# A change to a kernel

A Trainium2 kernel in raw Bass. Each change is traced through the code before it is run; then its result is given, and at the end why.

## The inputs

From the reference program:

~~~python
kernel_name = 'mk_gnn_resnorm_d2_gnn_r32_7a3b46'
~~~

The reference program's inputs, by name, type and shape:

~~~text
x: float32 [50000, 256]
src: int32 [25000]
dst: int32 [25000]
edge_attr_256: float32 [25000, 256]
L0_gnn_W_conv: float32 [4, 256, 256]
L0_gnn_b_conv: float32 [4, 256]
L0_gnn_W_edge: float32 [4, 256, 256]
L0_gnn_b_edge: float32 [4, 256]
L0_gnn_gamma: float32 [4, 256]
L0_gnn_beta: float32 [4, 256]
L1_gnn_W: float32 [256, 256]
L1_gnn_M: float32 [256, 256]
~~~

## The kernel

This version passes the check below. Parts that the changes do not touch are left out, as marked.

~~~python
from contextlib import ExitStack
import concourse.bass as bass
from concourse import mybir
ALU = mybir.AluOpType
ACT = mybir.ActivationFunctionType
F32 = mybir.dt.float32
I32 = mybir.dt.int32
U8 = mybir.dt.uint8
P = 128
D = 256
H = D // P
QUAD = 4
SLOTS = 4
N = 50000
E = 25000
LAYERS = 4
EPS = 1e-5
CHUNKS = -(-E // P)
EP = CHUNKS * P
EGROUPS = CHUNKS // QUAD
CH = CHUNKS // 2
NGROUPS = -(-N // (P * QUAD))
# ... lines 23 to 31 left out
def over_groups(eng, first, last, step):
    g = first
    while g < last and (g < SLOTS or g % SLOTS):
        step(*place(g))
        g += 1
    rounds = (last - g) // SLOTS
    if rounds > 0:
        with eng.Fori(g // SLOTS, g // SLOTS + rounds) as k:
            for q in range(SLOTS):
                step(k, q)
        g += SLOTS * rounds
    while g < last:
        step(*place(g))
        g += 1
def place(g):
    return g // SLOTS, g % SLOTS
def ahead(k, q, by=1):
    turn, q = (q + by) // SLOTS, (q + by) % SLOTS
    return (k + turn if turn > 0 else k - -turn if turn < 0 else k), q
def behind(k, q, by=1):
    return ahead(k, q, -by)
def number(k, q):
    return SLOTS * k + q, q % 2, SLOTS // 2 * k + q // 2
def starts(k, q, groups):
    return isinstance(k, int) and SLOTS * k + q < groups
def wait(eng, sem, value):
    if not isinstance(value, int) or value > 0:
        eng.wait_ge(sem, value)
def wait_alone(eng, sem, value, passed):
    wait(eng, sem, value)
    if not isinstance(value, int):
        eng.sem_inc(passed, 1)
def gnn_kernel(nc, x, src, dst, edge, w_conv, b_conv, w_edge, b_edge, gamma, beta, l1_w, l1_m, out):
    ctx = ExitStack()
    with ctx:
        def sb(name, shape, dt=F32):
            return ctx.enter_context(nc.sbuf_tensor(name, shape, dt))
        def sem(name):
            return ctx.enter_context(nc.semaphore(name))
        def slots(name, n=2):
            return [sem(f"{name}{i}") for i in range(n)]
        nodes = nc.dram_tensor("nodes", [NP, D], F32).ap()
        sums = nc.dram_tensor("sums", [SUMS, D], F32).ap()
        edge_t = nc.dram_tensor("edge_t", [EGROUPS, P, H * QUAD * P], F32).ap()
# ... lines 76 to 81 left out
        edge_v = edge.rearrange("(c p) f -> p c f", p=P)
# ... lines 83 to 90 left out
        be = sb("be", [P, LAYERS, H])
# ... lines 92 to 94 left out
        ident = sb("ident", [P, P])
# ... lines 96 to 115 left out
        stats = sb("stats", [P, H, NGROUPS, 6])
        mv = sb("mv", [P, H, 2])
        rstd = sb("rstd", [P, H])
        scale = sb("scale", [P, H])
        shift = sb("shift", [P, H])
        tmp = sb("tmp", [P, H])
        diag = sb("diag", [P, H, P])
        scale_row = sb("scale_row", [P, D])
# ... lines 124 to 130 stand in the diff
        mid = sb("mid", [P, 2, QUAD, D])
        res = sb("res", [P, 2, QUAD, D])
        drow = sb("drow", [P, 2, QUAD * P], I32)
        same = sb("same", [P, 2, QUAD, P])
        same_all = sb("same_all", [P, CHUNKS, P], U8)
        ln_stats = sb("ln_stats", [P, 2, QUAD, 6])
        ln_mv = sb("ln_mv", [P, 2, QUAD, 2])
        ln_std = sb("ln_std", [P, 2, QUAD])
# ... lines 139 to 151 stand in the diff
        raw_loaded = sem("raw_loaded")
        const_made = sem("const_made")
        prep = sem("prep")
        prep_pe = sem("prep_pe")
        links_made = sem("links_made")
        tables_stored = sem("tables_stored")
        stage_copied = sem("stage_copied")
        row_idx_loaded = sem("row_idx_loaded")
# ... lines 160 to 166 stand in the diff
        got_scaled = sem("got_scaled")
        msg_summed = sem("msg_summed")
        msg_made = sem("msg_made")
        e_turned = sem("e_turned")
        e_turned_out = sem("e_turned_out")
        e_product = sem("e_product")
        e_updated = sem("e_updated")
        sums_made = sem("sums_made")
        sums_out = sem("sums_out")
        sums_stored, e_stored = map(slots, ("sums_stored", "e_stored"))
# ... lines 177 to 182 left out
        rows_loaded, dn_got = slots("rows_loaded", SLOTS), slots("dn_got", SLOTS)
        nodes_stored, x_loaded = slots("nodes_stored"), slots("x_loaded")
# ... lines 185 to 190 left out
        back = sem("back")
        rows_out = sem("rows_out")
        ln = sem("ln")
        bn = sem("bn")
        bn_row = sem("bn_row")
# ... lines 196 to 201 stand in the diff
        steps = sem("row_steps")
        NS = (EGROUPS + 1) // 2, EGROUPS // 2
        ND = NGROUPS // 2
        NS4 = [len(range(q, EGROUPS, SLOTS)) for q in range(SLOTS)]
        ND4 = [len(range(q, NGROUPS, SLOTS)) for q in range(SLOTS)]
        SPARSE = LAYERS + 2
        LAST = LAYERS
        FINAL = LAYERS + 1
        BN_STEPS = 6
        LN_STEPS = 4
        def ln_read(d, k, q, ago=0):
            return LN_STEPS * (NGROUPS * (d - LAST) + SLOTS * k + q - ago) + 2
        block = ctx.enter_context(nc.Block())
        @block.sync
        def _(sp):
# ... lines 217 to 223 left out
            for to, of in ((bc, b_conv), (be, b_edge), (gam, gamma), (bet, beta)):
                sp.dma_start(to[:, :, :], of).then_inc(loaded, 16)
            sp.wait_ge(const_made, 4)
            sp.dma_start(row_of_v, zero_rows[:, :]).then_inc(tables_stored, 16)
            sp.dma_start(sums[ZERO:ZERO + P, :], res[:, 0, 0, :]).then_inc(tables_stored, 16)
            sp.wait_ge(tables_stored, 32)
            def sparse_load(s, k, q):
                g, p, i = number(k, q)
                u, v = NS[p] * s + i, NS4[q] * s + k
                if s == 0:
# ... lines 234 to 250 stand in the diff
                sp.dma_start(sums_v[:, bass.ds(g * QUAD, QUAD), :], res[:, p, :, :]).then_inc(sums_stored[p], 16)
                if s < LAYERS:
                    wait_alone(sp, e_updated, H * (EGROUPS * s + g + 1), sp_passed)
                    sp.dma_start(edge_t[bass.ds(g, 1), :, :].rearrange("o p f -> (o p) f"),
                                 tout[:, p, :, :].rearrange("p h j -> p (h j)")).then_inc(e_stored[p], 16)
            def dense_load(d, k, q):
                g, p, i = number(k, q)
                wait_alone(sp, turned, NGROUPS * d + g - SLOTS + 1, sp_passed)
                if d == FINAL:
                    wait_alone(sp, ln, ln_read(d, k, q, SLOTS), sp_passed)
                table = x_v if d == 0 else nodes_v
                sp.dma_start(rows[:, q, :, :], table[:, bass.ds(g * QUAD, QUAD), :]).then_inc(rows_loaded[q], 16)
            def input_load(k, q):
                g, p, i = number(k, q)
                wait_alone(sp, ln, ln_read(LAST, k, q, 2), sp_passed)
                sp.dma_start(ein[:, p, :].rearrange("p (t f) -> p t f", f=D),
                             x_v[:, bass.ds(g * QUAD, QUAD), :]).then_inc(x_loaded[p], 16)
            def dense_store(d, k, q):
                g, p, i = number(k, q)
                if d < LAST:
                    wait_alone(sp, rows_out, NGROUPS * d + g + 1, sp_passed)
                else:
                    wait_alone(sp, ln_out, NGROUPS * (d - LAST) + g + 1, sp_passed)
                table = out_v if d == FINAL else nodes_v
                sp.dma_start(table[:, bass.ds(g * QUAD, QUAD), :], res[:, p, :, :]).then_inc(nodes_stored[p], 16)
            for s in range(SPARSE):
                if s > 0:
# ... lines 278 to 291 stand in the diff
                sp.dma_start(run_last[:, :, :], edges[:, :, P - 1, :]).then_inc(runs_loaded, 16)
                sp.dma_start(run_first[:, :, :], edges[:, :, 0, :]).then_inc(runs_loaded, 16)
                if s > 0:
                    for p in range(2):
                        sp.wait_ge(nodes_stored[p], 16 * ND * s)
                else:
                    for p in range(2):
                        sp.wait_ge(rows_scattered[p], 16 * QUAD * NS[p])
                    sp.dma_start(row_idx[:, :], row_of_v).then_inc(row_idx_loaded, 16)
                for g in range(SLOTS - 1):
                    dense_load(s, *place(g))
# ... lines 303 to 318 left out
                for p in range(2):
                    sp.wait_ge(nodes_stored[p], 16 * ND * (s + 1))
        @block.gpsimd
        def _(pool):
            nc.gpsimd.memset(ones[:, :], 1.0).then_inc(const_made, 1)
            nc.gpsimd.memset(res[:, 0, :, :], 0.0).then_inc(const_made, 1)
# ... lines 325 to 334 left out
            pool.wait_ge(prep, 10)
# ... lines 336 to 342 left out
            for s in range(SPARSE):
# ... lines 344 to 355 left out
                def sparse_step(k, q):
# ... lines 357 to 359 left out
                def sparse_gather(k, q):
# ... lines 361 to 363 left out
                    nc.gpsimd.tensor_copy(idx[:, q, :], src_i[:, bass.ds(g * QUAD, QUAD)]).then_inc(idx_staged, 1)
                    wait_alone(pool, idx_staged, (EGROUPS + NGROUPS) * s + g + 1, pool_passed)
                    if s < FINAL:
                        wait_alone(pool, msg_made, EGROUPS * s + g - SLOTS + 1, pool_passed)
                    else:
                        wait_alone(pool, seg_turned, g - SLOTS + 1, pool_passed)
                    for c in range(QUAD):
                        gather(x if s == 0 else nodes, idx[:, q, c:c + 1], got[:, q, c, :], sp_got[q])
                if s > 0:
                    for p in range(2):
                        pool.wait_ge(nodes_stored[p], 16 * ND * s)
                else:
                    pool.wait_ge(prep, 10)
# ... lines 377 to 381 left out
                for q in range(SLOTS):
                    pool.wait_ge(sp_got[q], 16 * QUAD * NS4[q] * (s + 1))
                def dense_gather(k, q):
# ... lines 385 to 387 left out
                    nc.gpsimd.tensor_copy(idx[:, q, :], row_idx[:, bass.ds(g * QUAD, QUAD)]).then_inc(idx_staged, 1)
                    wait_alone(pool, idx_staged, (EGROUPS + NGROUPS) * s + EGROUPS + g + 1, pool_passed)
                    if s < FINAL:
                        wait_alone(pool, turned, NGROUPS * s + g - SLOTS + 1, pool_passed)
                    else:
                        wait_alone(pool, ln, ln_read(s, k, q, SLOTS), pool_passed)
# ... lines 394 to 396 left out
                for p in range(2):
                    pool.wait_ge(sums_stored[p], 16 * NS[p] * (s + 1))
                pool.wait_ge(runs_stored, 16 * (s + 1))
                over_groups(pool, 0, NGROUPS, dense_gather)
                for q in range(SLOTS):
                    pool.wait_ge(dn_got[q], 16 * QUAD * ND4[q] * (s + 1))
        @block.tensor
        def _(pe):
            pe.wait_ge(prep, 1)
            pe.wait_ge(const_made, 8)
            for i, ps in enumerate((ps_in, ps_agg, ps_out)):
                for h in range(2):
                    last = nc.tensor.transpose(ps[:, 0, h * CH:(h + 1) * CH], rawf[:, i, h, :], ident[0:CH, 0:CH])
            last.then_inc(prep_pe, 1)
            pe.wait_ge(prep, 2)
            nc.tensor.matmul(ps_back[:, 0, 0:CHUNKS], sel_last[:, :], dcol[:, :], start=True, stop=True)
            nc.tensor.matmul(ps_back[:, 1, 0:CHUNKS], sel_first[:, :], dcol[:, :], start=True,
                             stop=True).then_inc(prep_pe, 1)
            pe.wait_ge(loaded, 16 * 8)
            def sparse(s):
                def turn_edges(k, q):
# ... lines 418 to 436 stand in the diff
                    g, p, i = number(k, q)
# ... lines 438 to 444 stand in the diff
                            last = nc.tensor.matmul(ps_out[:, ho, :], we[:, s, h, ho * P:(ho + 1) * P], src_t[:, h, :],
                                                    start=(h == 0), stop=(h == H - 1))
                        last.then_inc(e_product, 1)
                def sum_messages(k, q):
                    g, p, i = number(k, q)
                    pe.wait_ge(same_made, EGROUPS * s + g + 1)
                    pe.wait_ge(msg_made, EGROUPS * s + g + 1)
                    wait(pe, sums_out, EGROUPS * s + g)
                    for c in range(QUAD):
                        last = nc.tensor.matmul(as_rows(ps_agg)[:, c, :], same[:, p, c, :], mid[:, p, c, :],
# ... lines 455 to 469 stand in the diff
                    g, p, i = number(k, q)
                    u, v = NS[p] * s + i, NS4[q] * s + k
                    pe.wait_ge(sp_got[q], 16 * QUAD * (v + 1))
                    pe.wait_ge(same_made, EGROUPS * s + g + 1)
                    wait(pe, seg_turned_out, H * g)
                    for c in range(QUAD):
                        for h in range(H):
                            last = nc.tensor.matmul(ps_in[:, h, c * P:(c + 1) * P], got[:, q, c, h * P:(h + 1) * P],
                                                    same[:, p, c, :], start=True, stop=True)
                    last.then_inc(seg_turned, 1)
                def times_m(k, q):
                    g, p, i = number(k, q)
                    pe.wait_ge(seg_turned_out, H * (g + 1))
                    wait(pe, sums_out, EGROUPS * s + g)
# ... lines 484 to 487 left out
                    last.then_inc(sums_made, 1)
                def step(k, q):
                    sum_turned(k, q)
                    times_m(*behind(k, q))
# ... lines 492 to 494 left out
            def runs(s):
                pe.wait_ge(runs_loaded, 32 * (s + 1))
                pe.wait_ge(links_made, 2)
                pe.wait_ge(sums_out, EGROUPS * (s + 1))
# ... lines 499 to 504 left out
            def dense(d):
                wl = min(d, LAYERS - 1)
                def turn_in(k, q):
# ... lines 508 to 510 left out
                    wait(pe, scaled, H * (NGROUPS * d + g))
# ... lines 512 to 515 left out
                    if d < FINAL:
                        pe.wait_ge(dn_got[q], 16 * QUAD * (v + 1))
                        wait(pe, added, H * (NGROUPS * d + g))
# ... lines 519 to 523 left out
                def main(k, q):
                    g, p, i = number(k, q)
                    G = NGROUPS * d + g
                    if d < FINAL:
                        pe.wait_ge(added, H * (G + 1))
                        for ho in range(H):
                            wait(pe, activated, H * G - H + 1 + ho)
# ... lines 531 to 534 left out
                    else:
                        pe.wait_ge(scaled, H * (G + 1))
                        wait(pe, ln, ln_read(d, k, q, 2) - 1)
# ... lines 538 to 542 left out
                def turn_back(k, q):
                    g, p, i = number(k, q)
                    pe.wait_ge(activated, H * (NGROUPS * d + g + 1))
                    if d < LAST:
                        wait(pe, rows_out, NGROUPS * d + g)
                    else:
                        wait(pe, ln, ln_read(d, k, q, 1))
# ... lines 550 to 554 left out
                def step(k, q):
                    turn_in(*ahead(k, q))
                    main(k, q)
                    if d < FINAL and not starts(k, q, 1):
                        turn_back(*behind(k, q))
                end = NGROUPS - 1
                turn_in(0, 0)
                over_groups(pe, 0, end, step)
                main(*place(end))
                if d < FINAL:
                    turn_back(*place(end - 1))
                    turn_back(*place(end))
            for s in range(SPARSE):
                sparse_final() if s == FINAL else sparse(s)
                runs(s)
                dense(s)
                if s < LAYERS:
                    pe.wait_ge(bn, BN_STEPS * (s + 1))
                    for h in range(H):
                        last = nc.tensor.matmul(ps_back[:, 0, h * P:(h + 1) * P], ones[:, :], diag[:, h, :],
                                                start=True, stop=True)
                    last.then_inc(bn_row, 1)
                    pe.wait_ge(bn_row_out, s + 1)
# ... lines 578 to 617 stand in the diff
                        act.wait_ge(seg_turned, g + 1)
                        wait(act, sums_made, EGROUPS * s + g - 1)
# ... lines 620 to 632 stand in the diff
                    g, p, i = number(k, q)
                    G = NGROUPS * d + g
                    act.wait_ge(turned, G + 1)
                    for h in range(H):
                        if d == FINAL:
                            wait(act, product, H * NGROUPS * FINAL + g - 1)
                            nc.scalar.copy(tin[:, p, h, :], ps_in[:, h, :]).then_inc(scaled, 1)
                        else:
                            wait(act, product, H * (G - 1))
                            nc.scalar.activation(tin[:, p, h, :], ps_in[:, h, :], ACT.Identity,
                                                 bias=shift[:, h:h + 1], scale=scale[:, h:h + 1]).then_inc(scaled, 1)
                def activate(k, q):
                    g, p, i = number(k, q)
                    G = NGROUPS * d + g
                    for ho in range(H):
                        act.wait_ge(product, H * G + ho + 1)
                        if not starts(k, q, 2):
                            wait(act, back, G - 1)
                            if d < LAYERS:
                                wait(act, counted, H * (G - 1))
                        nc.scalar.activation(tout[:, p, ho, :], ps_out[:, ho, :], ACT.Relu,
                                             bias=bc[:, wl, ho:ho + 1]).then_inc(activated, 1)
                def deviations(k, q):
                    g, p, i = number(k, q)
                    g = NGROUPS * (d - LAST) + g
# ... lines 658 to 663 stand in the diff
                        deviations(*behind(k, q, 2))
                    if d == FINAL and not starts(k, q, 1):
# ... lines 666 to 671 stand in the diff
                elif d < FINAL:
                    act.wait_ge(bn, BN_STEPS * min(d, LAYERS))
                scale_in(0, 0)
                over_groups(act, 0, end, step)
# ... lines 676 to 683 stand in the diff
                    act.wait_ge(back, NGROUPS * s)
                    act.wait_ge(counted, H * NGROUPS * s)
                sparse(s)
                if s < LAYERS:
                    for p in range(2):
                        act.wait_ge(e_stored[p], 16 * NS[p] * (s + 1))
                dense(s)
                if s < LAYERS:
                    act.wait_ge(bn, BN_STEPS * s + 1)
                    nc.scalar.activation(bn_std[:, :], mv[:, :, 1], ACT.Sqrt, bias=eps[:, 0:1]).then_inc(bn_std_made, 1)
                    act.wait_ge(bn_row, s + 1)
                    nc.scalar.copy(scale_row[:, :], ps_back[:, 0, 0:D]).then_inc(bn_row_out, 1)
        @block.vector
        def _(dve):
            dve.wait_ge(raw_loaded, 48)
            nc.vector.tensor_copy(rawf[:, :, :, :], raw[:, :, :, :]).then_inc(prep, 1)
            dve.wait_ge(prep_pe, 1)
            nc.vector.tensor_copy(dcol[:, :], ps_in[:, 0, 0:CHUNKS]).then_inc(prep, 1)
            nc.vector.tensor_copy(src_i[:, :], ps_out[:, 0, 0:CHUNKS]).then_inc(prep, 1)
            nc.vector.tensor_copy(dnext[:, :], ps_agg[:, 0, 0:CHUNKS]).then_inc(prep, 1)
            nc.vector.memset(prev_last[:, 0:1], -1.0).then_inc(prep, 1)
            dve.wait_ge(prep_pe, 2)
            nc.vector.tensor_copy(prev_last[:, 1:CHUNKS], ps_back[:, 0, 0:CHUNKS - 1]).then_inc(prep, 1)
            nc.vector.tensor_copy(first_row[:, :], ps_back[0:CH, 1, 0:CHUNKS]).then_inc(prep, 1)
            dve.wait_ge(const_made, 8)
            nc.vector.tensor_copy(j_f[:, :], j_i[:, :]).then_inc(prep, 1)
            dve.wait_ge(prep, 8)
            nc.vector.tensor_tensor(flag[:, :], prev_last[:, :], dcol[:, :], ALU.is_equal).then_inc(steps, 1)
            nc.vector.tensor_tensor(span_f[:, :], span_i[:, :], j_f[:, :], ALU.subtract).then_inc(steps, 1)
            dve.wait_ge(steps, 2)
            nc.vector.tensor_tensor(span_f[:, :], span_f[:, :], flag[:, :], ALU.mult).then_inc(steps, 1)
            dve.wait_ge(steps, 3)
            nc.vector.tensor_tensor(row_i[:, :], span_f[:, :], j_f[:, :], ALU.add).then_inc(steps, 1)
            nc.vector.tensor_tensor(flag[:, :], dnext[:, :], dcol[:, :], ALU.is_equal).then_inc(steps, 1)
            dve.wait_ge(steps, 5)
            nc.vector.scalar_tensor_tensor(out=node_i[:, :], in0=flag[:, :], scalar=float(PAD_DST), in1=dcol[:, :],
                                           op0=ALU.mult, op1=ALU.add).then_inc(steps, 1)
# ... lines 721 to 723 left out
            nc.vector.memset(tmp[:, :], 0.0).then_inc(prep, 1)
            nc.vector.memset(mv[:, :, :], 0.0).then_inc(prep, 1)
            nc.vector.memset(scale[:, :], 1.0).then_inc(prep, 1)
            nc.vector.memset(shift[:, :], 0.0).then_inc(prep, 1)
            nc.vector.memset(eps[:, :], EPS).then_inc(prep, 1)
            dve.wait_ge(loaded, 16 * 8)
            dve.wait_ge(prep, 13)
            def sparse(s):
                def find_same(k, q):
                    g, p, i = number(k, q)
                    u, v = NS[p] * s + i, NS4[q] * s + k
                    if s < FINAL:
                        wait(dve, sums_made, EGROUPS * s + g - 1)
                    else:
                        wait(dve, seg_turned, g - 1)
                    kept = same_all[:, bass.ds(g * QUAD, QUAD), :]
# ... lines 740 to 742 left out
                    dve.wait_ge(drow_loaded[p], 16 * (u + 1))
                    nc.vector.tensor_tensor(
                        same[:, p, :, :], drow[:, p, :].rearrange("p (c j) -> p c j", c=QUAD),
                        dcol[:, bass.ds(g * QUAD, QUAD)].unsqueeze(2).to_broadcast([P, QUAD, P]),
                        ALU.is_equal).then_inc(same_made, 1)
                    dve.wait_ge(same_made, g + 1)
                    nc.vector.tensor_copy(kept, same[:, p, :, :]).then_inc(same_kept, 1)
# ... lines 750 to 759 stand in the diff
                    g, p, i = number(k, q)
                    u, v = NS[p] * s + i, NS4[q] * s + k
# ... lines 762 to 770 stand in the diff
                                            scale_row[:, :].unsqueeze(1).to_broadcast([P, QUAD, D]),
# ... lines 772 to 793 stand in the diff
                dve.wait_ge(runs_product, s + 1)
                dve.wait_ge(runs_loaded, 32 * (s + 1))
                if s > 0:
# ... lines 797 to 824 stand in the diff
                    G = NGROUPS * d + g
                    for h in range(H):
                        dve.wait_ge(scaled, H * G + h + 1)
                        nc.vector.tensor_tensor(tin[:, p, h, :], ps_agg[:, h, :], tin[:, p, h, :],
                                                ALU.add).then_inc(added, 1)
                def count(k, q, full):
                    g, p, i = number(k, q)
                    G = NGROUPS * d + g
                    for h in range(H):
                        dve.wait_ge(activated, H * G + h + 1)
                        to = stats[:, h, bass.ds(g, 1), :].rearrange("p o s -> p (o s)")
                        if full:
                            of = tout[:, p, h, :]
                        else:
                            of = tout[:, p, h, :].rearrange("p (t j) -> p t j", j=P)[:, :, 0:P - 1]
                        nc.vector.bn_stats(to, of).then_inc(counted, 1)
                def copy_rows(k, q):
                    g, p, i = number(k, q)
                    u, v = ND * d + i, ND4[q] * d + k
                    dve.wait_ge(back, NGROUPS * d + g + 1)
                    wait(dve, nodes_stored[p], 16 * u)
# ... lines 846 to 886 stand in the diff
                over_groups(dve, FULL, end, step(False))
                if d < LAYERS:
# ... lines 889 to 898 stand in the diff
                for h in range(H):
                    last = nc.vector.bn_aggr(mv[:, h, :], stats[:, h, :, :].rearrange("p g s -> p (g s)"))
                last.then_inc(bn, 1)
                dve.wait_ge(bn, done + 1)
                dve.wait_ge(bn_std_made, d + 1)
                nc.vector.reciprocal(rstd[:, :], bn_std[:, :]).then_inc(bn, 1)
                dve.wait_ge(bn, done + 2)
                nc.vector.tensor_tensor(scale[:, :], rstd[:, :], gam[:, d, :], ALU.mult).then_inc(bn, 1)
                dve.wait_ge(bn, done + 3)
                nc.vector.tensor_tensor(tmp[:, :], mv[:, :, 0], scale[:, :], ALU.mult).then_inc(bn, 1)
                for h in range(H):
                    last = nc.vector.tensor_scalar(diag[:, h, :], ident[:, :], scale[:, h:h + 1], None, ALU.mult)
                last.then_inc(bn, 1)
                dve.wait_ge(bn, done + 5)
                nc.vector.tensor_tensor(shift[:, :], bet[:, d, :], tmp[:, :], ALU.subtract).then_inc(bn, 1)
# ... lines 914 to 920 left out
def kernel(x, src, dst, edge_attr_256, L0_gnn_W_conv, L0_gnn_b_conv, L0_gnn_W_edge, L0_gnn_b_edge, L0_gnn_gamma,
# ... lines 922 to 925 left out
    def pad(a, rows, value=0):
# ... lines 927 to 950 left out
    got = run_bass_kernel_spmd(nc, [feeds], core_ids=[0])
    return got.results[0]["out_nodes"][0:N]
~~~

## The check

Each version is built for the chip and then run in the instruction-level simulator with its race detector on. The run must end, and the outputs must be finite and agree with the reference within bounds. A version can fail by a data race, a semaphore race, a deadlock, NaN or inf, wrong values, a read of memory that it has not written, or a refusal by the build. The simulator fills memory that was never written with NaN and refuses most reads of bytes that still belong to an earlier tile.

## Change 1, to the kernel above

~~~diff
--- before.py
+++ after.py
@@ -124,7 +124,7 @@
         idx = sb("idx", [P, SLOTS, QUAD], I32)
         row_idx = sb("row_idx", [P, TILES], I32)
         got = sb("got", [P, SLOTS, QUAD, D])
-        ein = sb("ein", [P, 2, QUAD * D])
+        ein = sb("ein", [P, SLOTS, QUAD * D])
         rows = sb("rows", [P, SLOTS, QUAD, D])
         tin = sb("tin", [P, 2, H, QUAD * P])
         tout = sb("tout", [P, 2, H, QUAD * P])
@@ -139,13 +139,19 @@
         eps = sb("eps", [P, 1])
         bn_std = sb("bn_std", [P, H])
         ln_rstd = sb("ln_rstd", [P, 2, QUAD])
+        ln_bias = sb("ln_bias", [P, 2, QUAD])
         run_last = sb("run_last", [CH, 2, D])
         run_first = sb("run_first", [CH, 2, D])
         run_sum = sb("run_sum", [CH, 2, D])
+        def ln_input(d, q):
+            if d < FINAL or q < 2:
+                return mid[:, q % 2, :, :]
+            return tout[:, q - 2, :, :].rearrange("p h (k f) -> p (h k) f", f=D)
         def bank2(name):
             return ctx.enter_context(nc.psum_tensor(name, [P, H, QUAD * P], F32))
         ps_in, ps_agg, ps_out, ps_back = (bank2(n) for n in ("ps_in", "ps_agg", "ps_out", "ps_back"))
         ps_final = ps_out, ps_back
+        ps_edges = ps_in, ps_back
         def as_rows(ps):
             return ps[:, :, :].rearrange("p h (k f) -> p (h k) f", f=D)
         loaded = sem("loaded")
@@ -160,7 +166,7 @@
         idx_staged = sem("idx_staged")
         rows_scattered = slots("rows_scattered")
         sp_got = slots("sp_got", SLOTS)
-        e_loaded, drow_loaded = map(slots, ("e_loaded", "drow_loaded"))
+        e_loaded, drow_loaded = slots("e_loaded", SLOTS), slots("drow_loaded")
         e_shifted = sem("e_shifted")
         same_made = sem("same_made")
         same_kept = sem("same_kept")
@@ -196,6 +202,7 @@
         bn_row_out = sem("bn_row_out")
         ln_rstd_made = sem("ln_rstd_made")
         ln_std_made = sem("ln_std_made")
+        ln_factored = sem("ln_factored")
         ln_out = sem("ln_out")
         sp_passed, pool_passed, dve_passed = sem("sp_passed"), sem("pool_passed"), sem("dve_passed")
         bn_std_made = sem("bn_std_made")
@@ -234,17 +241,17 @@
                     wait_alone(sp, same_made, g - 1, sp_passed)
                     sp.dma_start(drow[:, p, :], dst_groups[bass.ds(g, 1), :].to_broadcast([P, QUAD * P])).then_inc(
                         drow_loaded[p], 16)
-                    if not starts(k, q, 2):
-                        wait_alone(sp, e_turned, g - 1, sp_passed)
-                        wait_alone(sp, msg_summed, g - 1, sp_passed)
-                    sp.dma_start(ein[:, p, :].rearrange("p (c f) -> p c f", f=D),
-                                 edge_v[:, bass.ds(g * QUAD, QUAD), :]).then_inc(e_loaded[p], 16)
+                    if not starts(k, q, SLOTS):
+                        wait_alone(sp, e_turned, g - SLOTS + 1, sp_passed)
+                        wait_alone(sp, msg_summed, g - SLOTS + 1, sp_passed)
+                    sp.dma_start(ein[:, q, :].rearrange("p (c f) -> p c f", f=D),
+                                 edge_v[:, bass.ds(g * QUAD, QUAD), :]).then_inc(e_loaded[q], 16)
                 elif s < FINAL:
-                    wait_alone(sp, e_shifted, EGROUPS * (s - 1) + g - 1, sp_passed)
+                    wait_alone(sp, e_shifted, EGROUPS * (s - 1) + g - SLOTS + 1, sp_passed)
                     if s <= LAYERS - 1:
-                        wait_alone(sp, e_product, H * (EGROUPS * s + g - 1), sp_passed)
-                    sp.dma_start(ein[:, p, :],
-                                 edge_t[bass.ds(g, 1), :, :].rearrange("o p f -> (o p) f")).then_inc(e_loaded[p], 16)
+                        wait_alone(sp, e_product, H * (EGROUPS * s + g - SLOTS + 1), sp_passed)
+                    sp.dma_start(ein[:, q, :],
+                                 edge_t[bass.ds(g, 1), :, :].rearrange("o p f -> (o p) f")).then_inc(e_loaded[q], 16)
             def sparse_store(s, k, q):
                 g, p, i = number(k, q)
                 wait_alone(sp, sums_out, EGROUPS * s + g + 1, sp_passed)
@@ -278,14 +285,15 @@
                     if s <= LAYERS:
                         for p in range(2):
                             sp.wait_ge(e_stored[p], 16 * NS[p] * s)
-                sparse_load(s, 0, 0)
+                for g in range(2):
+                    sparse_load(s, *place(g))
                 def sparse_step(k, q):
-                    sparse_load(s, *ahead(k, q))
+                    sparse_load(s, *ahead(k, q, 2))
                     if not starts(k, q, 1):
                         sparse_store(s, *behind(k, q))
-                over_groups(sp, 0, EGROUPS - 1, sparse_step)
-                sparse_store(s, *place(EGROUPS - 2))
-                sparse_store(s, *place(EGROUPS - 1))
+                over_groups(sp, 0, EGROUPS - 2, sparse_step)
+                for g in range(EGROUPS - 3, EGROUPS):
+                    sparse_store(s, *place(g))
                 for p in range(2):
                     sp.wait_ge(sums_stored[p], 16 * NS[p] * (s + 1))
                 edges = sums[0:EP, :].rearrange("(h q p) f -> q h p f", h=2, q=CH)
@@ -418,19 +426,19 @@
                     g, p, i = number(k, q)
                     u, v = NS[p] * s + i, NS4[q] * s + k
                     if s == 0:
-                        pe.wait_ge(e_loaded[p], 16 * (u + 1))
-                        wait(pe, e_turned_out, H * g)
+                        pe.wait_ge(e_loaded[q], 16 * (v + 1))
+                        wait(pe, e_turned_out, H * (g - 1))
                         for h in range(H):
                             for c in range(QUAD):
                                 last = nc.tensor.transpose(
-                                    ps_in[:, h, c * P:(c + 1) * P],
-                                    ein[:, p, c * D + h * P:c * D + (h + 1) * P], ident[:, :])
+                                    ps_edges[p][:, h, c * P:(c + 1) * P],
+                                    ein[:, q, c * D + h * P:c * D + (h + 1) * P], ident[:, :])
                     else:
                         pe.wait_ge(e_shifted, EGROUPS * (s - 1) + g + 1)
-                        wait(pe, msg_summed, EGROUPS * s + g)
+                        wait(pe, msg_summed, EGROUPS * s + g - 1)
                         for c in range(QUAD):
                             for h in range(H):
-                                last = nc.tensor.transpose(as_rows(ps_in)[:, c, h * P:(h + 1) * P],
+                                last = nc.tensor.transpose(as_rows(ps_edges[p])[:, c, h * P:(h + 1) * P],
                                                            tin[:, p, h, c * P:(c + 1) * P], ident[:, :])
                     last.then_inc(e_turned, 1)
                 def update_edges(k, q):
@@ -438,7 +446,7 @@
                     G = EGROUPS * s + g
                     if s == 0:
                         pe.wait_ge(e_turned_out, H * (g + 1))
-                    src_t = tin[:, p, :, :] if s == 0 else ein[:, p, :].rearrange("p (h j) -> p h j", h=H)
+                    src_t = tin[:, p, :, :] if s == 0 else ein[:, q, :].rearrange("p (h j) -> p h j", h=H)
                     for ho in range(H):
                         wait(pe, e_updated, H * G - H + 1 + ho)
                         for h in range(H):
@@ -455,15 +463,14 @@
                                                 start=True, stop=True)
                     last.then_inc(sums_made, 1)
                 def step(k, q):
-                    turn_edges(k, q)
-                    if s == 0:
-                        sum_messages(k, q)
+                    if not (isinstance(k, int) and SLOTS * k + q == EGROUPS - 1):
+                        turn_edges(*ahead(k, q))
+                    if s < LAYERS:
                         update_edges(k, q)
-                    else:
-                        if s < LAYERS:
-                            update_edges(k, q)
-                        sum_messages(k, q)
-                over_groups(pe, 0, EGROUPS, step)
+                    sum_messages(k, q)
+                turn_edges(0, 0)
+                over_groups(pe, 0, EGROUPS - 1, step)
+                step(*place(EGROUPS - 1))
             def sparse_final():
                 s = FINAL
                 def sum_turned(k, q):
@@ -578,40 +585,37 @@
         @block.scalar
         def _(act):
             def sparse(s):
+                def messages(k, q):
+                    g, p, i = number(k, q)
+                    act.wait_ge(msg_summed, EGROUPS * s + g + 1)
+                    wait(act, sums_made, EGROUPS * s + g - 1)
+                    nc.scalar.activation(mid[:, p, :, :], got[:, q, :, :], ACT.Relu).then_inc(msg_made, 1)
+                def updates(k, q):
+                    g, p, i = number(k, q)
+                    for ho in range(H):
+                        act.wait_ge(e_product, H * (EGROUPS * s + g) + ho + 1)
+                        wait(act, e_stored[p], 16 * (NS[p] * s + i))
+                        nc.scalar.activation(tout[:, p, ho, :], ps_out[:, ho, :], ACT.Relu,
+                                             bias=be[:, s, ho:ho + 1]).then_inc(e_updated, 1)
+                def results(k, q):
+                    g, p, i = number(k, q)
+                    act.wait_ge(sums_made, EGROUPS * s + g + 1)
+                    wait(act, sums_stored[p], 16 * (NS[p] * s + i))
+                    nc.scalar.copy(res[:, p, :, :], as_rows(ps_agg)).then_inc(sums_out, 1)
+                def edges_out(k, q):
+                    g, p, i = number(k, q)
+                    for h in range(H):
+                        act.wait_ge(e_turned, g + 1)
+                        wait(act, e_product, H * (g - 1))
+                        nc.scalar.copy(tin[:, p, h, :], ps_edges[p][:, h, :]).then_inc(e_turned_out, 1)
                 def step(k, q):
-                    g, p, i = number(k, q)
-                    u, v = NS[p] * s + i, NS4[q] * s + k
-                    G = EGROUPS * s + g
-                    def messages():
-                        act.wait_ge(msg_summed, G + 1)
-                        wait(act, sums_made, G - 1)
-                        nc.scalar.activation(mid[:, p, :, :], got[:, q, :, :], ACT.Relu).then_inc(msg_made, 1)
-                    def updates():
-                        for ho in range(H):
-                            act.wait_ge(e_product, H * G + ho + 1)
-                            wait(act, e_stored[p], 16 * u)
-                            nc.scalar.activation(tout[:, p, ho, :], ps_out[:, ho, :], ACT.Relu,
-                                                 bias=be[:, s, ho:ho + 1]).then_inc(e_updated, 1)
-                    def results():
-                        act.wait_ge(sums_made, G + 1)
-                        wait(act, sums_stored[p], 16 * u)
-                        nc.scalar.copy(res[:, p, :, :], as_rows(ps_agg)).then_inc(sums_out, 1)
-                    if s == FINAL:
-                        results()
-                        return
-                    if s == 0:
-                        for h in range(H):
-                            act.wait_ge(e_turned, G + 1)
-                            wait(act, e_product, H * (G - 1))
-                            nc.scalar.copy(tin[:, p, h, :], ps_in[:, h, :]).then_inc(e_turned_out, 1)
-                        messages()
-                        results()
-                        updates()
-                    else:
-                        messages()
-                        if s < LAYERS:
-                            updates()
-                        results()
+                    if s == 0 and not (isinstance(k, int) and SLOTS * k + q == EGROUPS - 1):
+                        edges_out(*ahead(k, q))
+                    messages(k, q)
+                    if not starts(k, q, 1):
+                        results(*behind(k, q))
+                    if s < LAYERS:
+                        updates(k, q)
                 def turned_sums(k, q):
                     g, p, i = number(k, q)
                     for h in range(H):
@@ -620,13 +624,16 @@
                         nc.scalar.copy(tin[:, p, h, :], ps_in[:, h, :]).then_inc(seg_turned_out, 1)
                 def final_step(k, q):
                     turned_sums(k, q)
-                    step(*behind(k, q))
+                    results(*behind(k, q))
                 if s == FINAL:
                     turned_sums(0, 0)
                     over_groups(act, 1, EGROUPS, final_step)
+                else:
+                    if s == 0:
+                        edges_out(0, 0)
+                    over_groups(act, 0, EGROUPS - 1, step)
                     step(*place(EGROUPS - 1))
-                else:
-                    over_groups(act, 0, EGROUPS, step)
+                results(*place(EGROUPS - 1))
             def dense(d):
                 wl = min(d, LAYERS - 1)
                 def scale_in(k, q):
@@ -658,6 +665,15 @@
                     act.wait_ge(ln, LN_STEPS * (g + 1))
                     nc.scalar.activation(ln_std[:, p, :], ln_mv[:, p, :, 1], ACT.Sqrt, bias=eps[:, 0:1]).then_inc(
                         ln_std_made, 1)
+                def ln_rows(k, q):
+                    g, p, i = number(k, q)
+                    g = NGROUPS * (d - LAST) + g
+                    act.wait_ge(ln_factored, g + 1)
+                    wait(act, nodes_stored[p], 16 * (ND * d + i))
+                    for t in range(QUAD):
+                        last = nc.scalar.activation(res[:, p, t, :], ln_input(d, q)[:, t, :], ACT.Identity,
+                                                    bias=ln_bias[:, p, t:t + 1], scale=ln_rstd[:, p, t:t + 1])
+                    last.then_inc(ln_out, 1)
                 def step(k, q):
                     scale_in(*ahead(k, q))
                     if d == LAST and not starts(k, q, 2):
@@ -666,6 +682,8 @@
                         deviations(*behind(k, q))
                     if d < FINAL:
                         activate(k, q)
+                    if d >= LAST and not starts(k, q, 2):
+                        ln_rows(*behind(k, q, 2))
                 end = NGROUPS - 1
                 if d == 0:
                     act.wait_ge(prep, 13)
@@ -676,8 +694,10 @@
                 if d < FINAL:
                     activate(*place(end))
                 if d >= LAST:
-                    for g in range(end - (2 if d == LAST else 1), end + 1):
-                        deviations(*place(g))
+                    for g in range(end - 2, end + 1):
+                        if d == LAST or g > end - 2:
+                            deviations(*place(g))
+                        ln_rows(*place(g))
             act.wait_ge(loaded, 16 * 8)
             for s in range(SPARSE):
                 if 0 < s < LAYERS:
@@ -750,10 +770,10 @@
                 def shift_edges(k, q):
                     g, p, i = number(k, q)
                     u, v = NS[p] * s + i, NS4[q] * s + k
-                    dve.wait_ge(e_loaded[p], 16 * (u + 1))
+                    dve.wait_ge(e_loaded[q], 16 * (v + 1))
                     wait(dve, e_turned, EGROUPS * s + g - 1)
                     for h in range(H):
-                        last = nc.vector.tensor_scalar(tin[:, p, h, :], ein[:, p, h * QUAD * P:(h + 1) * QUAD * P],
+                        last = nc.vector.tensor_scalar(tin[:, p, h, :], ein[:, q, h * QUAD * P:(h + 1) * QUAD * P],
                                                        shift[:, h:h + 1], None, ALU.add)
                     last.then_inc(e_shifted, 1)
                 def messages(k, q):
@@ -762,9 +782,9 @@
                     G = EGROUPS * s + g
                     dve.wait_ge(sp_got[q], 16 * QUAD * (v + 1))
                     if s == 0:
-                        dve.wait_ge(e_loaded[p], 16 * (u + 1))
+                        dve.wait_ge(e_loaded[q], 16 * (v + 1))
                         nc.vector.tensor_tensor(got[:, q, :, :], got[:, q, :, :],
-                                                ein[:, p, :].rearrange("p (c f) -> p c f", f=D),
+                                                ein[:, q, :].rearrange("p (c f) -> p c f", f=D),
                                                 ALU.add).then_inc(msg_summed, 1)
                         return
                     nc.vector.tensor_tensor(got[:, q, :, :], got[:, q, :, :],
@@ -772,22 +792,24 @@
                                             ALU.mult).then_inc(got_scaled, 1)
                     dve.wait_ge(got_scaled, G - EGROUPS + 1)
                     dve.wait_ge(e_turned, G + 1)
-                    nc.vector.tensor_tensor(got[:, q, :, :], as_rows(ps_in), got[:, q, :, :],
+                    nc.vector.tensor_tensor(got[:, q, :, :], as_rows(ps_edges[p]), got[:, q, :, :],
                                             ALU.add).then_inc(msg_summed, 1)
                 def step(k, q):
                     if s < FINAL:
                         messages(k, q)
-                    if 0 < s < FINAL:
-                        shift_edges(*ahead(k, q))
+                    if 0 < s < FINAL and not (isinstance(k, int) and SLOTS * k + q == EGROUPS - 2):
+                        shift_edges(*ahead(k, q, 2))
                     find_same(*ahead(k, q))
                 if s > 0:
                     dve.wait_ge(same_kept, EGROUPS)
                 if 0 < s < FINAL:
                     dve.wait_ge(bn_row_out, s if s < LAYERS else LAYERS)
-                    shift_edges(0, 0)
+                    for g in range(2):
+                        shift_edges(*place(g))
                 find_same(0, 0)
                 end = EGROUPS - 1
-                over_groups(dve, 0, end, step)
+                over_groups(dve, 0, end - 1, step)
+                step(*place(end - 1))
                 if s < FINAL:
                     messages(*place(end))
             def runs(s):
@@ -797,28 +819,26 @@
                     dve.wait_ge(runs_stored, 16 * s)
                 nc.vector.tensor_tensor(run_sum[:, :, :], ps_agg[0:CH, :, 0:D], run_first[:, :, :],
                                         ALU.add).then_inc(runs_summed, 1)
-            def ln_variance(d, k, q):
+            def ln_variance(d, k, q, of):
                 p = q % 2
                 done = ln_read(d, k, q)
                 dve.wait_ge(ln, done)
                 for t in range(QUAD):
-                    last = nc.vector.bn_stats(ln_stats[:, p, t, :], mid[:, p, t, :])
+                    last = nc.vector.bn_stats(ln_stats[:, p, t, :], of[:, t, :])
                 last.then_inc(ln, 1)
                 wait_alone(dve, ln, done + 1, dve_passed)
                 for t in range(QUAD):
                     last = nc.vector.bn_aggr(ln_mv[:, p, t, :], ln_stats[:, p, t, :])
                 last.then_inc(ln, 1)
-            def ln_rows(d, k, q):
+            def ln_factors(d, k, q):
                 g, p, i = number(k, q)
                 g = NGROUPS * (d - LAST) + g
                 dve.wait_ge(ln_std_made, g + 1)
+                wait(dve, ln_out, g - 1)
                 nc.vector.reciprocal(ln_rstd[:, p, :], ln_std[:, p, :]).then_inc(ln_rstd_made, 1)
                 dve.wait_ge(ln_rstd_made, g + 1)
-                wait(dve, nodes_stored[p], 16 * (ND * d + i))
-                for t in range(QUAD):
-                    last = nc.vector.tensor_scalar(res[:, p, t, :], mid[:, p, t, :], ln_mv[:, p, t, 0:1],
-                                                   ln_rstd[:, p, t:t + 1], ALU.subtract, ALU.mult)
-                last.then_inc(ln_out, 1)
+                nc.vector.scalar_tensor_tensor(out=ln_bias[:, p, :], in0=ln_mv[:, p, :, 0], scalar=-1.0,
+                                               in1=ln_rstd[:, p, :], op0=ALU.mult, op1=ALU.mult).then_inc(ln_factored, 1)
             def dense(d):
                 def add_sums(k, q):
                     g, p, i = number(k, q)
@@ -846,41 +866,41 @@
                     nc.vector.tensor_copy(res[:, p, :, :], as_rows(ps_back)).then_inc(rows_out, 1)
                 def last_conv_rows(k, q):
                     g, p, i = number(k, q)
-                    wait(dve, ln_out, NGROUPS * (d - LAST) + g - 1)
+                    wait(dve, ln_out, g - 1)
                     dve.wait_ge(x_loaded[p], 16 * (i + 1))
                     dve.wait_ge(back, NGROUPS * d + g + 1)
                     nc.vector.scalar_tensor_tensor(
                         out=mid[:, p, :, :], in0=ein[:, p, :].rearrange("p (t f) -> p t f", f=D), scalar=2.0,
                         in1=as_rows(ps_back), op0=ALU.mult, op1=ALU.add).then_inc(ln, 2)
-                    ln_variance(d, k, q)
+                    ln_variance(d, k, q, mid[:, p, :, :])
                 def final_rows(k, q):
                     g, p, i = number(k, q)
                     u, v = ND * d + i, ND4[q] * d + k
-                    wait(dve, ln_out, NGROUPS * (d - LAST) + g - 1)
+                    to = ln_input(d, q)
+                    wait(dve, ln_out, NGROUPS * (d - LAST) + g - SLOTS + 1)
                     dve.wait_ge(dn_got[q], 16 * QUAD * (v + 1))
                     dve.wait_ge(product, H * NGROUPS * FINAL + g + 1)
-                    nc.vector.tensor_tensor(mid[:, p, :, :], as_rows(ps_final[p]), got[:, q, :, :],
-                                            ALU.add).then_inc(ln, 1)
+                    nc.vector.tensor_tensor(to, as_rows(ps_final[p]), got[:, q, :, :], ALU.add).then_inc(ln, 1)
                     dve.wait_ge(ln, ln_read(d, k, q) - 1)
-                    nc.vector.scalar_tensor_tensor(out=mid[:, p, :, :], in0=mid[:, p, :, :], scalar=0.0,
-                                                   in1=rows[:, q, :, :], op0=ALU.max, op1=ALU.add).then_inc(ln, 1)
-                    ln_variance(d, k, q)
+                    nc.vector.scalar_tensor_tensor(out=to, in0=to, scalar=0.0, in1=rows[:, q, :, :],
+                                                   op0=ALU.max, op1=ALU.add).then_inc(ln, 1)
+                    ln_variance(d, k, q, to)
                     if not starts(k, q, 1):
-                        ln_rows(d, *behind(k, q))
+                        ln_factors(d, *behind(k, q))
                 def step(full):
                     def run(k, q):
                         add_sums(*ahead(k, q))
                         if d < LAYERS:
                             count(k, q, full)
                         if d == LAST and not starts(k, q, 2):
-                            ln_rows(d, *behind(k, q, 2))
+                            ln_factors(d, *behind(k, q, 2))
                         if not starts(k, q, 1):
                             (copy_rows if d < LAST else last_conv_rows)(*behind(k, q))
                     return run
                 end = NGROUPS - 1
                 if d == FINAL:
                     over_groups(dve, 0, NGROUPS, final_rows)
-                    ln_rows(d, *place(end))
+                    ln_factors(d, *place(end))
                     return
                 add_sums(0, 0)
                 over_groups(dve, 0, FULL, step(True))
@@ -889,10 +909,10 @@
                     count(*place(end), False)
                 for g in (end - 1, end):
                     if d == LAST:
-                        ln_rows(d, *place(g - 1))
+                        ln_factors(d, *place(g - 1))
                     (copy_rows if d < LAST else last_conv_rows)(*place(g))
                 if d == LAST:
-                    ln_rows(d, *place(end))
+                    ln_factors(d, *place(end))
             def batch_norm(d):
                 done = BN_STEPS * d
                 dve.wait_ge(counted, H * NGROUPS * (d + 1))
~~~

### Trace

1. Hunks in order.
- `ein` goes from 2 to SLOTS slots. `ln_bias`, `ln_input` (mid or tout) and `ps_edges = ps_in, ps_back` are new.
- `e_loaded` becomes 4 semaphores; `ln_factored` is new.
- SP: `sparse_load` uses slot q and runs two groups ahead; the store tail is longer.
- PE: `turn_edges` runs one group ahead into `ps_edges[p]`, and at s == 0 `update_edges` now precedes `sum_messages`.
- ACT: sparse is reordered (`edges_out` ahead, `results` behind), and `ln_rows` moves here.
- DVE: `shift_edges` runs two ahead, `ln_factors` replaces `ln_rows`, and `final_rows` writes `ln_input`.

2. Sizes. EGROUPS = 196/4 = 49, NGROUPS = 98. `ein` grows by 2·1024·4 = 8192 bytes per partition. A full SBUF sum cannot be formed from the printed lines. The PSUM tensors stay at 4 × 2 banks.

3. Loop ends.
- SP: loads 0 and 1, then steps 0..46 load 2..48 and store 0..45, and the tail stores 46, 47, 48.
- PE: `turn_edges(0, 0)`, then steps 0..47 turn 1..48, and step 48 skips the turn.
- ACT: steps 0..48 give results 0..47, then `results(*place(EGROUPS - 1))`.
- DVE: over_groups(0, 47) is 0..3, a loop k = 1..10 (4..43), then 44..46. Step 47 has an integer k, so its shift is skipped. Shifts therefore cover 0..48. The counts agree.

4. Does a four-slot `ein` load overwrite a live slot? At s = 0, g = 4 waits for `e_turned` ≥ 1 and `msg_summed` ≥ 1, so group 0 is used up. At s ≥ 1, `e_shifted ≥ EGROUPS*(s-1)+g-3` and, for s < LAYERS, where `update_edges` reads the slot too, `e_product ≥ H*(EGROUPS*s+g-3)` cover group g-4. Readers wait for `e_loaded[q] ≥ 16*(v+1)`, with v counting the trips of that slot; PE's `update_edges` at s ≥ 1 is behind it through `turn_edges`' wait for `e_shifted`. This is closed.

5. Can the reordered sparse phase deadlock? At a middle group 10, PE turns 11, needing `e_shifted` of 11 (DVE step 9) and `msg_summed` ≥ 49s+10 (messages 9).
- Update 10 needs updates 9, which ACT issues after messages 9 and results 8. Results 8 needs sums 8, already issued by PE.
- Sum 10 needs messages 10 and results 9, and ACT issues these in that order.
- SP's load of 12 at step 10 needs `same_made` ≥ 11, made by DVE step 9.
No cycle appears.

6. First use of each PSUM tensor at s = 0. The prologue uses all four. PE transposes into ps_in, ps_agg and ps_out; DVE copies ps_in (prep 2), ps_out (`src_i`, prep 3) and ps_agg (`dnext`, prep 4). PE then passes `pe.wait_ge(prep, 2)` and writes ps_back. DVE reads that with `prev_last[:, 1:CHUNKS], ps_back[:, 0, 0:CHUNKS - 1]` (prep 6) and `first_row[:, :], ps_back[0:CH, 1, 0:CHUNKS]` (prep 7). PE's only later wait before sparse is `pe.wait_ge(loaded, 16 * 8)`, which counts DMAs of constants.

7. ps_in first: `turn_edges(0, 0)` overwrites it after prep ≥ 2, which includes the `dcol` copy. That bank is safe.

8. ps_back: does anything order `turn_edges(1)` after the DVE copies? It is PE's first action in step 0. Its waits are `e_loaded[1]` ≥ 16 and `wait(pe, e_turned_out, H * (g - 1))` with g = 1, value 0, which `wait` drops. The destination is `ps_edges[1]` = ps_back, both h, all 512 columns.
- `e_loaded[1]` comes from SP's `sparse_load(0, 1)`. There `same_made` has value 0, and `starts(k, q, SLOTS)` drops the other waits. SP's printed earlier waits are `const_made` 4 and `tables_stored` 32.
- `const_made` reaches 8 before PE's first transpose, so it cannot show that prep 6 or 7 is done.
- Lines 217 to 223 on SP are left out and are not guessed at.
On the printed lines the PE write and the two DVE reads of ps_back are unordered. Before the change the first such PE write was `turn_back` in dense(0), far behind waits on DVE work.

9. ps_out, same question. Formerly at s = 0 `sum_messages(0)` came before `update_edges(0)`, and its `pe.wait_ge(same_made, 1)` followed DVE's whole prologue, so `src_i` had been copied. Now `update_edges(0)` goes first. It waits for `e_turned_out` ≥ 2, from ACT's `edges_out(0, 0)`, which waits only for `e_turned`; the `e_updated` value is -1 or 0 and is dropped. ACT itself has waited only for `loaded`. Prep ≥ 2 does not include prep 3. So the first product matmuls into ps_out are unordered against `src_i[:, :], ps_out[:, 0, 0:CHUNKS]` too. ps_agg stays covered, since `sum_messages` still waits for `same_made`.

10. Does the hardware close either pair? No: the Trainium skill's PSUM page says the chip does not arbitrate between a TensorE write and a VectorE access of one bank and quadrant but raises a collision error, so semaphores must guard them. PE and DVE are separate queues, and a long DMA in between is only a matter of timing.

11. Later layers of ps_back: sparse(s) for s = 1..4 comes after `pe.wait_ge(bn_row_out, s)`, which follows ACT's read of ps_back. `turn_edges` of g waits for `msg_summed ≥ 49s+g-1`, so messages(g-2) has read the bank. The gap belongs to s = 0 alone.

12. Layer norm on ACT.
- `ln_rows` waits for `ln_factored` and `nodes_stored[p]`. `ln_bias` and `ln_rstd` are rewritten only after `ln_out ≥ g-1`, and `ln_mv` is read on DVE itself, whose waits for its own later `ln` increments in `ln_variance` come before it rewrites that slot.
- The bias is -mean·rstd with scale rstd, the same formula as before; [P, 1] bias and scale are legal for ACTIVATE.
- FINAL group 0 waits for `ln_out` ≥ 98-3 = 95, while LAST group 96 still reads mid[0]. However `dn_got` of FINAL follows the pool's `nodes_stored ≥ 16*ND*5`, whose stores waited for `ln_out` of every LAST group. That closes it.
- `tout` as input for q ≥ 2: the FINAL `product` wait follows all LAST `turn_back` reads on PE. Reuse four groups later waits for `ln_out ≥ 98+g-3`.

13. Weighing. Slots, loop ends and layer norm hold. The finding is in the first sparse group: PE's early write of ps_back, and right after it the early write of ps_out, lost their ordering behind DVE's prologue reads. Usual timing would leave values correct, but no printed semaphore orders the accesses, so a race detector that follows ordering should report it. The forecast is a data race on PSUM, met at s = 0.

Verdict before the run: it fails with a data race (chance of passing: 17 in 100).

### Result

The version failed with a data race.

~~~text
PsumBankConflict: PSUM bank conflict (core 0): PE WRITE(ps_back) and the earlier DVE READ(ps_back) both use PSUM bank 6, partitions 0-31, and nothing orders them: the earlier instruction is DVE instruction #6 and engine PE is only synchronized with DVE instructions through #2.
Prior Instruction I-11540 : DVE TensorCopy wait:S[prep_pe]>=2 out=[dt.float32@prev_last_set+1:[[196, 128], [1, 195]]] in=[dt.float32@ps_back_set:[[1024, 128], [1, 195]]]  update:S[prep]++1
Current Instruction I-5320 :  PE Matmult wait:S[e_loaded1]>=16 out=[dt.float32@ps_back_set:[[1024, 128], [1, 128]]] in=[dt.float32@ident_set:[[128, 128], [1, 128]], dt.float32@ein_set+1024:[[4096, 128], [1, 128]]] start_tensor_calc=True stop_tensor_calc=True is_transpose=True tile_size=(128, 128) tile_position=(0, 0) 
~~~

## Trying a fix

Step 8 found this. The DVE read is `prev_last`, instruction #6 and prep 6; the PE write is `turn_edges(1)`, gated by `e_loaded1` at 16; #2 is PE's wait for prep 2. Step 9's `ps_out` gap needs prep 3. One wait for prep 7 covers both.

~~~diff
--- before.py
+++ after.py
@@ -421,4 +421,5 @@
             nc.tensor.matmul(ps_back[:, 1, 0:CHUNKS], sel_first[:, :], dcol[:, :], start=True,
                              stop=True).then_inc(prep_pe, 1)
+            pe.wait_ge(prep, 7)
             pe.wait_ge(loaded, 16 * 8)
             def sparse(s):
~~~

Prep 7 comes from the `first_row` copy, after `src_i`, `dnext` and `prev_last`, so every prologue read of PSUM precedes PE's sparse writes. DVE needs only `prep_pe` 2 to reach it, which PE has already issued, so no cycle appears on the printed lines. The reordered loops keep their counts. The remaining risk is a later fault that this first-group conflict hid, above all in layer norm's move to ACT; a pass is likely. Chance of passing: 84 in 100.

The patched version passed the check.

The run confirms that `pe.wait_ge(prep, 7)` cures the reported conflict; the patched version was not run on a chip. The `ps_out` half was never reported alone, so only the code shows it. The patch takes it that no left-out line raises `prep` or reads PSUM in the prologue; the printed increments agree, since they add up to the values in `dve.wait_ge(prep, 8)` and `dve.wait_ge(prep, 13)`. Group 0's transposes into `ps_in`, already safe at prep 2, now wait for prep 7 as well.

## Why change 1 failed

A write to a PSUM bank must be ordered after another engine's earlier reads of the same bank and quadrant; a wait for a DMA or for constants shows this only where that work was itself ordered after the reads. Before the change `ps_in` took the edge transposes, behind the `dcol` copy, and `same_made` guarded `ps_out`.

By the Trainium skill's PSUM page, TensorE and VectorE on one bank and quadrant at once raise a collision and spoil data; a chip is exposed whenever they overlap.

The trace in hindsight. The forecast was right, by the real cause. Step 8 decided it: the dropped `e_turned_out` wait and a load semaphore left PE with only its early `prep` wait to order it behind DVE.

Step 8 left SP's unprinted lines open; the message settles that they do not order the pair. Step 9's second pair, `update_edges` into `ps_out` against the `src_i` copy, was not run to a report. The code supports it, and the patched version closes it, since `prep` 7 covers increment 3. The passing run also agrees with the closings in steps 4, 5 and 12. Step 12 leaves out that ACT's `deviations` reads `ln_mv` too; `ln_factors` waits for `ln_std_made` before DVE rewrites that slot, so its closing stands.

To carry over. When a PSUM tensor gets a new early writer, or a matmul moves ahead of a wait, list the earlier accesses that other engines make to those banks and quadrants, a prologue's included, and check that the writer's remaining waits cover each one, directly or through a chain.
